# A change to a kernel

A Trainium2 kernel in raw Bass. Each change is traced through the code before it is run; then its result is given, and at the end why.

## The inputs

From the reference program:

~~~python
kernel_name = 'mk_gnn_ffn_d1_gnn_r32_d356f4'
~~~

The reference program's inputs, by name, type and shape:

~~~text
x: float32 [10000, 512]
src: int32 [10000]
dst: int32 [10000]
L0_gnn_W_self: float32 [3, 512, 512]
L0_gnn_W_neigh: float32 [3, 512, 512]
L0_gnn_b: float32 [3, 512]
L0_ffn_Wg: float32 [512, 8]
L0_ffn_W1: float32 [8, 512, 64]
L0_ffn_b1: float32 [8, 64]
L0_ffn_W2: float32 [8, 64, 512]
L0_ffn_b2: float32 [8, 512]
L0_ffn_ln_g: float32 [512]
L0_ffn_ln_b: float32 [512]
L0_ffn_out_g: float32 [512]
L0_ffn_out_b: float32 [512]
~~~

## The kernel

This version passes the check below. Parts that the changes do not touch are left out, as marked.

~~~python
from contextlib import ExitStack
import concourse.bass as bass
from concourse import mybir
ALU = mybir.AluOpType
ACT = mybir.ActivationFunctionType
AX = mybir.AxisListType
F32 = mybir.dt.float32
F16 = mybir.dt.float16
I32 = mybir.dt.int32
U32 = mybir.dt.uint32
P = 128
N = 10000
E = 10000
D = 512
KC = D // P
LAYERS = 3
EXPERTS = 8
HIDDEN = 64
EPT = P - 1
T = -(-E // EPT)
TN = -(-N // P)
# ... lines 22 to 27 stand in the diff
CARRY = 2.0 ** 14
WUP = 2.0 ** 12
LN_UP = 2.0 ** 10
H_UP = 2.0 ** 14
FF_UP = 2.0 ** 13
Y_LN, Y_H = 2.0 ** 8, 2.0 ** 13
ROOT_D = 22.63
class Tile:
    def __init__(self, U, j, k, run=0):
        self.U, self.j, self.k, self.run = U, j, k, run
    def __add__(self, n):
        return Tile(self.U, self.j, self.k + n, self.run)
    @property
    def t(self):
        return self.j * self.U + self.k
    @property
    def n(self):
        return self.t + self.run * T
    def slot(self, ring):
        return self.k % ring
# ... lines 48 to 68 stand in the diff
def hold(eng, done, *waits):
    for _, n in waits:
        if not isinstance(n, int):
            eng.lower_val(n)
    eng.wait_ge(done, 1)
    for sem, n in waits:
        if not (isinstance(n, int) and n <= 0):
            eng.wait_ge(sem, n)
class NaturalSems:
    def __init__(self, sem):
# ... lines 79 to 92 left out
        self.ylo = sem("p0_ylo")
        self.sp = sem("p0_own")
        self.sev = sem("p0_self")
# ... lines 96 to 123 left out
        self.ylo = sem("ylo")
        self.sp = sem("own")
        self.sev = sem("self")
# ... lines 127 to 173 left out
def build(nc, x, src, dst, W_self, W_neigh, b, Wg, W1, b1, W2, b2, ln_g, ln_b, out_g, out_b, out):
    with ExitStack() as ctx:
# ... lines 176 to 179 left out
        def sem(name):
            return ctx.enter_context(nc.semaphore(name))
# ... lines 182 to 186 left out
        info = dram("node_info", [N, 2], F32)
        table = dram("slot_table", [SLOTS, 2], F32)
# ... lines 189 to 192 left out
        raw = sb("raw", [P, 2, KC, D])
        sq = sb("sq", [P, KC, D])
        ups = sb("ups", [P, 16])
        downs = sb("downs", [P, 16])
        nrm = sb("nrm", [P, 16])
        cmax = sb("cmax", [P, 16])
# ... lines 199 to 212 left out
        small = sb("small", [P, 16])
        ones = sb("ones", [P, P])
        iden = sb("iden", [P, P])
# ... lines 216 to 220 left out
        edge_no = sb("edge_no", [P, EPT])
        node_no_i = sb("node_no_i", [NP_, NF], I32)
        node_no = sb("node_no", [NP_, NF])
        tile128 = sb("tile128", [P, 1])
        rowval = sb("rowval", [P, 1])
        halfpow = sb("halfpow", [P, 2])
        mhalf2 = sb("mhalf2", [P, 2])
        expo = sb("expo", [P, 1], U32)
        colT = sb("colT", [P, T])
        srcT = sb("srcT", [P, T], U32)
        pinT = sb("pinT", [P, T], U32)
        poutT = sb("poutT", [P, T], U32)
        invdeg = sb("invdeg", [P, T])
        invs = sb("invs", [P, LAYERS, T])
# ... lines 235 to 239 left out
        X = [sb(f"X{i}", [P, D]) for i in range(2)]
        R = [sb(f"R{i}", [P, D]) for i in range(2)]
        RR = [sb(f"RR{i}", [P, D]) for i in range(2)]
        junk = sb("junk", [P, D])
        HH = [sb(f"HH{i}", [P, 2, D], F16) for i in range(2)]
        HT = [sb(f"HT{i}", [P, 2, KC, P], F16) for i in range(2)]
# ... lines 246 to 261 left out
        psA = [ps(f"psA{i}", [P, D]) for i in range(2)]
        psT = [ps(f"psT{i}", [P, 2, KC, P], F16) for i in range(2)]
        psY = [ps(f"psY{i}", [P, D]) for i in range(2)]
        psS = [ps(f"psS{i}", [P, D]) for i in range(2)]
# ... lines 266 to 271 stand in the diff
        s_cn = sem("s_cn")
        s_cmax = sem("s_cmax")
        s_nrm = sem("s_nrm")
# ... lines 275 to 283 left out
        s_epad = sem("s_epad")
        s_eload = sem("s_eload")
        s_tab = sem("s_tab")
        s_tabp = sem("s_tabp")
        s_infoz = sem("s_infoz")
        s_sc = [sem(f"s_scat{i}") for i in range(2)]
        s_nload = sem("s_nload")
        s_tload = sem("s_tload")
        s_tinit = sem("s_tinit")
        s_scat_in = sem("s_scat_in")
        s_scat_cp = sem("s_scat_cp")
        s_tables = sem("s_tables")
        def view(at, parts, n, dt=F32):
            v = area[0:parts, at:at + n]
            return v if dt is F32 else v.bitcast(dt)
        eDi, eNi, eSi = (view(P * i, T, EPT, I32) for i in range(3))
        eD, eN, eL, eCS, eEX, eM, eT1 = (view(P * (3 + i), T, P) for i in range(7))
        eCOL, eSLOT, eDEG, eDST, eSRC, eSC = (view(P * (10 + i), T, P) for i in range(6))
        pm_row = view(P * 16, 1, P)
        pm_col = view(P * 17, T, 2)
        dstT = view(P * 18, P, 80, U32)
        infoT = view(P * 19, P, 160).rearrange("p (t two) -> p t two", two=2)
        cpI = [view(P * (21 + i), P, 8, U32) for i in range(2)]
        cpV = [view(P * (21 + i) + 16, P, 16).rearrange("p (t two) -> p t two", two=2) for i in range(2)]
        zero = view(P * 23, NP_, 2 * NF)
        tinit = view(P * 25, T, 2 * P).rearrange("p (k two) -> p k two", two=2)
        stot = view(P * 27, T, 1)
        smat = view(P * 28, T, NP_)
        iu = view(P * 29, T, 2 * T)
        NB = 0
        nI = view(NB, NP_, 2 * NF).rearrange("p (k two) -> p k two", two=2)
        nZ, nCZ, nR, nSL, nDG = (view(NB + P * (2 + i), NP_, NF) for i in range(5))
        Fj = view(NB + P * 7, NP_, T)
        S1 = view(NB + P * 8, NP_, T)
        slotT = view(P * 9, P, 80, U32)
        ndT = view(P * 10, P, 160).rearrange("p (t two) -> p t two", two=2)
        tI = view(P * 12, T, 2 * P).rearrange("p (k two) -> p k two", two=2)
        tA = view(P * 14, T, P)
# ... lines 322 to 328 stand in the diff
        CG, CB = 8, 9
        FINAL = 10
        NPREP = 10
        ctx.enter_context(nc.allow_non_contiguous_dma(reason="the layernorm's gain and bias, as columns"))
        block = ctx.enter_context(nc.Block())
        EX_ = EXPERTS
# ... lines 335 to 337 left out
        def ring(at, n):
# ... lines 339 to 346 left out
        FH = [rawf[:, D * (2 + i):D * (3 + i)].bitcast(F16).rearrange("p (a n) -> p a n", a=2) for i in range(2)]
# ... lines 348 to 362 left out
        psG = psA[1]
        psO = psS[0]
        psW = psS[1][:, :].bitcast(F16)
        def products(eng, acc, lhs, w, stop=True):
            n = 0
            for c in range(KC):
                for a, bpart in ((0, 0), (0, 1), (1, 0)):
                    mm = eng.matmul(acc, lhs[:, a, c, :], w[:, bpart, c, :], start=(n == 0),
                                    stop=(stop and n == 3 * KC - 1))
                    n += 1
# ... lines 373 to 378 stand in the diff
                sp.dma_start(bias[:, l, :], b[l, :].partition_broadcast(P)).then_inc(s_bload, 16)
            sp.dma_start(b1b[:, :], b1.rearrange("e h -> (e h)").partition_broadcast(P)).then_inc(s_bload, 16)
            sp.dma_start(ogb[:, :], out_g.partition_broadcast(P)).then_inc(s_bload, 16)
            sp.dma_start(obb[:, :], out_b.partition_broadcast(P)).then_inc(s_bload, 16)
# ... lines 383 to 394 stand in the diff
                    sp.wait_ge(s_whi, m - 1)
                to = raw[:, m % 2, :, :]
                if name == "w1":
                    for c in range(KC):
                        sp.dma_start(to[:, c, :].rearrange("p (e h) -> p e h", e=EX_),
                                     W1[:, c * P:(c + 1) * P, :].rearrange("e p h -> p e h")).then_inc(s_wload[m % 2], 16)
                elif name == "w2":
                    w2f = W2.rearrange("e h d -> (e h) d")
                    for c in range(KC):
                        sp.dma_start(to[:, c, :], w2f[c * P:(c + 1) * P, :]).then_inc(s_wload[m % 2], 16)
                else:
# ... lines 406 to 414 stand in the diff
                rows = P if not (isinstance(t.t, int) and t.t == TN - 1) else NLAST
                sp.dma_start(X[t.slot(2)][0:rows, :], x[bass.ds(t.t * P, rows), :]).then_inc(s.x[t.slot(2)], 16)
            def store(t):
                rows = P if not (isinstance(t.t, int) and t.t == TN - 1) else NLAST
                sp.wait_ge(s.yhi, (t + 1).n)
                sp.wait_ge(s.ylo, (t + 1).n)
                sp.dma_start(Yd[0][bass.ds(t.t * P, rows), :], YB[t.slot(2)][0:rows, :]).then_inc(s.ys[t.slot(2)], 16)
                sp.wait_ge(s.sev, (t + 1).n)
                sp.dma_start(Sd0[bass.ds(t.t * P, rows), :], SB[t.slot(2)][0:rows, :]).then_inc(s.s2[t.slot(2)], 16)
            run_tiles(sp, 2, TN, [(4, load_x), (0, store)])
            for l in (1, 2):
# ... lines 426 to 430 left out
                def load_self(t, s=s, l=l):
                    after(sp, s.r, (t + -1).n)
                    sp.dma_start(Sl[t.slot(2)][:, :], Sd[l - 1][bass.ds(t.t * P, P), :]).then_inc(s.xs[t.slot(2)], 16)
                def store_self(t, s=s, l=l):
                    sp.wait_ge(s.sev, (t + 1).n)
                    sp.dma_start(Sd[l][bass.ds(t.t * P, P), :], SB[t.slot(2)][:, :]).then_inc(s.s2[t.slot(2)], 16)
# ... lines 437 to 443 left out
            def load_self3(t):
                after(sp, s.r, (t + -1).n)
                sp.dma_start(Sl[t.slot(2)][:, :], Sd[2][bass.ds(t.t * P, P), :]).then_inc(s.xs[t.slot(2)], 16)
            run_tiles(sp, 8, T, [(6, load_self3)], 2)
        @block.gpsimd
        def _(pool):
            node_limit = pool.alloc_register("node_limit")
            slot_limit = pool.alloc_register("slot_limit")
# ... lines 452 to 454 left out
            def link(ins):
                n[0] += 1
                ins.then_inc(s_pl, 1)
                pool.wait_ge(s_pl, n[0])
            pool.memset(ones[:, :], 1.0).then_inc(s_const, 1)
# ... lines 460 to 465 left out
            link(pool.iota(iota_i[:, 0:P], [[1, P]], base=0, channel_multiplier=0))
            link(pool.iota(iota_i[:, P:2 * P], [[EPT, P]], base=0, channel_multiplier=0))
            link(pool.iota(iota_i[:, 2 * P:2 * P + EPT], [[1, EPT]], base=1, channel_multiplier=EPT))
            link(pool.iota(iota_i[:, 3 * P - 1:3 * P], [[1, 1]], base=0, channel_multiplier=P))
            link(pool.iota(node_no_i[:, :], [[1, NF]], base=0, channel_multiplier=NF))
            link(pool.memset(rowval[:, :], 1.0))
            link(pool.memset(rowval[0:1, :], CARRY))
            link(pool.memset(halfpow[:, 0:1], 0.5))
            link(pool.memset(halfpow[:, 1:2], -0.5))
# ... lines 475 to 517 stand in the diff
                U = 4
                last = ph[l - 1]
                tiles = TN if l == 1 else T
                for i in range(2):
                    pool.wait_ge(last.ys[i], (2 if l == 3 else 1) * 16 * ((tiles + 1 - i) // 2))
                    if l == 1:
                        pool.wait_ge(last.s2[i], 16 * ((tiles + 1 - i) // 2))
                def gather(t, s=s, l=l):
                    i = t.slot(GRING)
                    after(pool, s.agg, (t + (1 - GRING)).n)
                    pool.tensor_copy(idx[0][i][:, :], srcT[:, bass.ds(t.t, 1)]).then_inc(s.idx, 1)
                    hold(pool, s_const, (s.idx, (t + 1).n))
                    pool.indirect_dma_start(G[i][:, :], None, Yd[l - 1][:, :],
                                            bass.IndirectOffsetOnAxis(ap=idx[0][i][:, 0:1], axis=0),
                                            bounds_check=node_limit, oob_is_err=False).then_inc(s.g[i], 16)
                def by_node(t, s=s, l=l):
# ... lines 534 to 540 left out
                    pool.tensor_copy(idx[1][i][:, :], pinT[:, bass.ds(t.t, 1)]).then_inc(done, 1)
                    to, frm = (Sl[i], Sd0) if l == 1 else (X[i], x)
                    hold(pool, s_const, (done, (own + 1).n))
                    pool.indirect_dma_start(to[:, :], None, frm[:, :],
                                            bass.IndirectOffsetOnAxis(ap=idx[1][i][:, 0:1], axis=0),
                                            bounds_check=node_limit, oob_is_err=False
                                            ).then_inc((s.x if l == 1 else s.xg)[i], 16)
                def norm(t, s=s, l=l):
# ... lines 549 to 554 left out
                    pool.tensor_tensor(scl[:, i:i + 1], ssm[:, i:i + 1], halfpow[:, 1:2], ALU.pow).then_inc(s.sc, 1)
                def put_y(t, s=s, l=l):
                    i = t.slot(2)
                    if not (isinstance(t.t, int) and t.t < 2):
                        pool.wait_ge(s.ys[i], (t + -2).landed(2))
                    pool.tensor_copy(idx[2][i][:, :], poutT[:, bass.ds(t.t, 1)]).then_inc(s.idx_out, 1)
# ... lines 561 to 570 left out
            def own(t):
                return Tile(t.U, t.j, t.k)
# ... lines 573 to 614 left out
        def _(act):
# ... lines 616 to 680 left out
            def own(t):
                return Tile(t.U, t.j, t.k)
# ... lines 683 to 729 left out
        def _(dve):
            n = [0]
            def link(ins):
                n[0] += 1
                ins.then_inc(s_dv, 1)
                dve.wait_ge(s_dv, n[0])
            dve.memset(eDi, -1).then_inc(s_epad, 1)
            dve.memset(eNi, -1).then_inc(s_epad, 1)
            dve.memset(eSi, 0).then_inc(s_epad, 1)
            dve.memset(zero, 0.0).then_inc(s_infoz, 1)
            link(dve.memset(tinit[:, :, 0:1], BIG))
            dve.memset(tinit[:, :, 1:2], 1.0).then_inc(s_infoz, 1)
            dve.wait_ge(s_const, 2)
# ... lines 743 to 747 left out
            link(dve.tensor_copy(node_no[:, :], node_no_i[:, :]))
            link(dve.tensor_reduce(small[0:24, 0:1], iden[0:24, 8:16], AX.X, ALU.add))
            dve.tensor_scalar(rowmask[:, :], small[0:24, 0:1], -1.0, 1.0, ALU.mult, ALU.add).then_inc(s_constv, 1)
            def scales(c, k):
                dve.wait_ge(s_nrm, k)
                if c == C["w1"]:
                    link(dve.tensor_reduce(small[:, 2:3], b1b[:, :], AX.X, ALU.max, apply_absolute_value=True))
                    link(dve.tensor_scalar(nrm[:, c:c + 1], small[:, 2:3], 1.0 / 32, nrm[:, c:c + 1], ALU.mult, ALU.max))
                bits = nrm[:, c:c + 1].bitcast(U32)
                link(dve.tensor_scalar(expo[:, :], bits, 0x7F800000, None, ALU.bitwise_and))
# ... lines 758 to 763 stand in the diff
            dve.tensor_scalar(small[:, 0:1], ones[:, 0:1], 1.0, None, ALU.mult).then_inc(s_bm, 1)
            for m, name in enumerate(NAMES):
                w = raw[:, m % 2, :, :]
                dve.wait_ge(s_wload[m % 2], 64 * (m // 2 + 1))
                if name == "w1":
                    dve.wait_ge(s_ffb, 1)
                    dve.tensor_tensor(b1b[:, :], psA[1][:, :], b1b[:, :], ALU.add).then_inc(s_b1done, 1)
                    dve.wait_ge(s_b1done, 1)
                    dve.wait_ge(s_ffb, 2)
                    link(dve.tensor_copy(bgb[:, :], psA[1][:, 0:EX_]))
                    for c in range(KC):
                        link(dve.tensor_scalar(w[:, c, :], w[:, c, :], gcol[:, c:c + 1], None, ALU.mult))
                    dve.tensor_scalar(small[:, 0:1], ones[:, 0:1], 1.0, None, ALU.mult).then_inc(s_wgain, 1)
                    for c in range(KC):
                        link(dve.tensor_scalar(wgs[:, c, :], wgr[:, c, :], gcol[:, c:c + 1], None, ALU.mult))
                    dve.tensor_scalar(small[:, 0:1], ones[:, 0:1], 1.0, None, ALU.mult).then_inc(s_wgain, 1)
                dve.wait_ge(s_cn, m + 1)
                link(dve.tensor_reduce(cmax[:, m:m + 1], psA[0][:, :], AX.X, ALU.max))
                dve.tensor_scalar(cmax[:, m:m + 1], cmax[:, m:m + 1], 1e-30, None, ALU.max).then_inc(s_cmax, 1)
# ... lines 783 to 785 left out
                dve.scalar_tensor_tensor(WT[name][:, 1, :, :].rearrange("p c n -> p (c n)"),
                                         w.rearrange("p c n -> p (c n)"), ups[:, m:m + 1],
                                         WT[name][:, 0, :, :].rearrange("p c n -> p (c n)"),
                                         ALU.mult, ALU.subtract).then_inc(s_wlo, 1)
            dve.wait_ge(s_cn, 9)
            link(dve.tensor_reduce(cmax[:, CG:CG + 1], psA[0][:, 0:EX_], AX.X, ALU.max))
            dve.tensor_scalar(cmax[:, CG:CG + 1], cmax[:, CG:CG + 1], 1e-30, None, ALU.max).then_inc(s_cmax, 1)
# ... lines 793 to 812 left out
            for c in (CG, c1, C["s0"]):
                link(dve.tensor_scalar(downs[:, c:c + 1], downs[:, c:c + 1], 1.0 / LN_UP, None, ALU.mult))
            for name in ("s1", "s2"):
                c = C[name]
                link(dve.tensor_scalar(downs[:, c:c + 1], downs[:, c:c + 1], 1.0 / H_UP, None, ALU.mult))
            link(dve.tensor_scalar(b2h, b2r[:, :], ups[0:24, c2:c2 + 1], None, ALU.mult))
            lo24 = sq[0:24, 1, :]
            hi24 = sq[0:24, 2, :]
            link(dve.scalar_tensor_tensor(lo24, b2r[:, :], ups[0:24, c2:c2 + 1], b2h, ALU.mult, ALU.subtract))
# ... lines 822 to 866 stand in the diff
            dve.wait_ge(s_nload, 16)
            link(dve.tensor_scalar(nZ, nI[:, :, 0], 0.0, None, ALU.is_equal))
            link(dve.tensor_tensor_scan(nCZ, ones[0:NP_, 0:NF], nZ, 0.0, ALU.mult, ALU.add))
            dve.tensor_copy(small[0:NP_, 5:6], nCZ[:, NF - 1:NF]).then_inc(s_tab, 1)
            dve.wait_ge(s_tabp, 4)
            link(dve.tensor_copy(small[0:NP_, 6:7], psA[1][0:NP_, 0:1]))
            link(dve.tensor_scalar(S1, psA[1][0:NP_, 1:1 + T], 1.0, None, ALU.add))
# ... lines 874 to 907 stand in the diff
                dve.wait_ge(s.x[i], t.landed(2))
                after(dve, s.rr, (t + -1).n)
                dve.bn_stats(st6[:, :], X[i][:, :]).then_inc(s.r, 1)
                hold(dve, s_const, (s.r, (t + 1).n))
# ... lines 912 to 914 left out
                dve.tensor_scalar(ssm[:, i:i + 1], mv[:, i, 1:2], LN_EPS, None, ALU.add).then_inc(s.ss, 1)
            def norm0(t):
# ... lines 917 to 926 left out
            def turn(t, l):
                s = ph[l]
                i = t.slot(2)
                dve.wait_ge(s.tr, (t + 1).n)
                after(dve, s.sp, (t + -1).n)
                dve.tensor_copy(HT[i][:, :, :, :], psT[i][:, :, :, :]).then_inc(s.ht, 1)
            def ylo(t, l):
                s = ph[l]
                i = t.slot(2)
                dve.wait_ge(s.yhi, (t + 1).n)
                k = Y_LN / (WUP * LN_UP) if l == 0 else Y_H / (WUP * H_UP)
                dve.scalar_tensor_tensor(YB[i][:, D:2 * D], psY[i][:, :], k, YB[i][:, 0:D], ALU.mult, ALU.subtract
                                         ).then_inc(s.ylo, 1)
            def sev(t, l):
                s = ph[l]
                i = t.slot(2)
                dve.wait_ge(s.sp, (t + 1).n)
                if not (isinstance(t.t, int) and t.t < 2):
                    dve.wait_ge(s.s2[i], (t + -2).landed(2))
# ... lines 946 to 953 stand in the diff
                after(dve, s.agg, (t + (1 - GRING)).n)
                dve.tensor_scalar(Sm[i][:, :], iota_row[:, :], colT[:, bass.ds(t.t, 1)], rowval[:, 0:1],
                                  ALU.is_equal, ALU.mult).then_inc(s.smat, 1)
            def carry_lo(t, l):
                s = ph[l]
                i, o = t.slot(2), (t + 1).slot(GRING)
                if isinstance(t.t, int) and t.t == T - 1:
                    return
                dve.wait_ge(s.chi, (t + 1).n - t.run)
                dve.scalar_tensor_tensor(G[o][0:1, D:2 * D], psA[0 if l == 3 else i][0:1, :], 1.0 / CARRY,
                                         G[o][0:1, 0:D], ALU.mult, ALU.subtract).then_inc(s.clo, 1)
            def combine(t, l):
                s = ph[l]
                i = t.slot(2)
                if l == 1:
                    dve.wait_ge(s.x[i], t.landed(2))
                else:
                    dve.wait_ge(s.xs[i], Tile(t.U, t.j, t.k, l - 2).landed(2))
                dve.wait_ge(s.agg, (t + 1).n)
                after(dve, s.rr, (t + -1).n)
                dve.scalar_tensor_tensor(R[i][:, :], psA[0 if l == 3 else i][:, :], invs[:, l - 1, bass.ds(t.t, 1)],
                                         Sl[i][:, :], ALU.mult, ALU.add).then_inc(s.r, 1)
            def sum_squares(t, l):
# ... lines 977 to 979 left out
                dve.scalar_tensor_tensor(junk[:, :], R[i][:, :], 0.0, R[i][:, :], ALU.max, ALU.mult,
                                         accum_out=ss[:, i:i + 1]).then_inc(s.dv2, 1)
# ... lines 982 to 988 left out
            def hlo(t, l):
# ... lines 990 to 992 left out
                dve.scalar_tensor_tensor(HH[i][:, 1, :], RR[i][:, :], scl[:, i:i + 1], HH[i][:, 0, :],
                                         ALU.mult, ALU.subtract).then_inc(s.hlo, 1)
# ... lines 995 to 1000 left out
            def own(t):
                return Tile(t.U, t.j, t.k)
# ... lines 1003 to 1119 left out
            def flo(t):
# ... lines 1121 to 1123 left out
                dve.scalar_tensor_tensor(FH[i][:, 1, :], HS[i], ups[:, CB:CB + 1], FH[i][:, 0, :],
                                         ALU.mult, ALU.subtract).then_inc(f3.hlo, 1)
# ... lines 1126 to 1139 left out
            def z_eps(t):
# ... lines 1141 to 1144 left out
                dve.tensor_scalar(zv[:, i:i + 1], zm[:, i, 1:2], LN_EPS, None, ALU.add).then_inc(f3.zv, 1)
# ... lines 1146 to 1150 left out
            def result(t):
# ... lines 1152 to 1156 left out
                if not (isinstance(t.t, int) and t.t < 2):
                    dve.wait_ge(f3.out[i], (t + -2).landed(2))
                dve.scalar_tensor_tensor(OUT[i], Z[i], zr[:, i:i + 1], X2[t.slot(8)], ALU.mult, ALU.add
                                         ).then_inc(f3.o, 1)
            run_tiles(dve, 8, T, [
# ... lines 1162 to 1164 left out
                (3, x2_eps), (-4, zf), (-1, both_hot), (3, x2_inverse), (6, lambda t: one_hot(t, 3)),
                (-4, z_stats), (-1, hot_difference), (3, inner_var), (4, lambda t: sum_floor(t, 3)), (-2, flo),
                (-4, z_mean_var), (-1, confidences), (2, xlo), (-4, z_eps), (-1, conf_hi), (-4, z_gain),
                (-1, conf_lo)], 2)
# ... lines 1169 to 1176 stand in the diff
                    for c in range(KC):
                        mm = pe.matmul(psA[1][:, :], bmat[:, c, :], raw[:, m % 2, c, :], start=(c == 0), stop=(c == KC - 1))
                    mm.then_inc(s_ffb, 1)
                    pe.wait_ge(s_b1done, 1)
                    for c in range(KC):
                        mm = pe.matmul(psA[1][:, 0:EX_], bmat[:, c, :], wgr[:, c, :], start=(c == 0), stop=(c == KC - 1))
                    mm.then_inc(s_ffb, 1)
                pe.wait_ge(s_sq, m + 1)
                after(pe, s_cmax, m)
                for c in range(KC):
                    mm = pe.matmul(psA[0][:, :], ones[:, :], sq[:, c, :], start=(c == 0),
                                   stop=(c == KC - 1 and name != "w2"))
                if name == "w2":
                    pe.wait_ge(s_sqb, 1)
                    mm = pe.matmul(psA[0][:, :], ones[0:EX_, :], sqb2[:, :], start=False, stop=True)
                mm.then_inc(s_cn, 1)
            pe.wait_ge(s_sq, 9)
            pe.wait_ge(s_cmax, 8)
            for c in range(KC):
# ... lines 1196 to 1223 stand in the diff
                pe.wait_ge(s.hhi, (t + 1).n)
                pe.wait_ge(s.hlo, (t + 1).n)
                after(pe, s.ht, (t + -1).n)
                for a in range(2):
                    for c in range(KC):
                        mm = pe.transpose(psT[i][:, a, c, :], HH[i][:, a, c * P:(c + 1) * P], iden16[:, :])
                mm.then_inc(s.tr, 1)
            def neigh(t, l):
                s = ph[l]
                i = t.slot(2)
                pe.wait_ge(s.ht, (t + 1).n)
                after(pe, s.ylo, (t + -1).n)
                products(pe, psY[i][:, :], HT[i], WT[f"n{l}"]).then_inc(s.y, 1)
            def own(t, l):
                s = ph[l]
# ... lines 1239 to 1245 stand in the diff
                g = t.slot(GRING)
                pe.wait_ge(s.g[g], t.landed(GRING))
                pe.wait_ge(s.smat, (t + 1).n)
                if isinstance(t.t, int) and t.t == 0:
                    pe.wait_ge(s.c0, t.run + 1)
                else:
                    pe.wait_ge(s.clo, t.n - t.run)
# ... lines 1253 to 1260 left out
            def own(t):
                return Tile(t.U, t.j, t.k)
            def up(t):
# ... lines 1264 to 1270 left out
                mm = products(pe, psG[:, 0:EX_], HT[i], wg16.rearrange("p c (a e) -> p a c e", a=2))
                mm.then_inc(f3.pre, 1)
            def turn_h(t):
# ... lines 1274 to 1281 left out
                for a in range(2):
                    for c in range(KC):
                        mm = pe.transpose(psH[:, a, c, :], FH[i][:, a, c * P:(c + 1) * P], iden16[:, :])
                mm.then_inc(f3.th2, 1)
            def turn_x(t):
# ... lines 1287 to 1291 left out
                for a in range(2):
                    for c in range(KC):
                        mm = pe.transpose(psX[:, a, c, :], HH[i][:, a, c * P:(c + 1) * P], iden16[:, :])
# ... lines 1295 to 1324 left out
~~~

## The check

Each version is built for the chip and then run in the instruction-level simulator with its race detector on. The run must end, and the outputs must be finite and agree with the reference within bounds. A version can fail by a data race, a semaphore race, a deadlock, NaN or inf, wrong values, a read of memory that it has not written, or a refusal by the build. The simulator fills memory that was never written with NaN and refuses most reads of bytes that still belong to an earlier tile.

## Change 1, to the kernel above

~~~diff
--- before.py
+++ after.py
@@ -22,6 +22,7 @@
 NLAST = N - (TN - 1) * P
 NP_, NF = 80, N // 80
 SLOTS = T * P
+STEP_SLOTS, STEP_SCATTER, STEP_TABLES = 4, 34, 58
 GRING = 4
 BIG = float(1 << 20)
 LN_EPS = 1e-5
@@ -48,21 +49,28 @@
     def landed(self, ring):
         before = self.run * ((T + ring - 1 - self.k % ring) // ring)
         return 16 * (self.j * (self.U // ring) + self.k // ring + 1 + before)
+def run_steps(eng, U, tiles, stages, begin, end, run=0):
+    offs = [o for o, _ in stages]
+    first = U if min(offs) >= 0 else U * (-(-(2 - min(offs)) // U))
+    last = first + (tiles - 1 - max(max(offs), 0) - first) // U * U
+    lo, hi = max(first, -(-begin // U) * U), min(last, end // U * U)
+    def step(j, k, peeled):
+        for off, f in stages:
+            if not peeled or 0 <= k + off < tiles:
+                f(Tile(U, j, k + off, run))
+    if hi - lo < 2 * U:
+        lo = hi = end
+    for t in range(begin, lo):
+        step(0, t, True)
+    if lo < hi:
+        with eng.Fori(lo // U, hi // U) as j:
+            for k in range(U):
+                step(j, k, False)
+    for t in range(hi, end):
+        step(0, t, True)
 def run_tiles(eng, U, tiles, stages, run=0):
     offs = [o for o, _ in stages]
-    lo = U if min(offs) >= 0 else U * (-(-(2 - min(offs)) // U))
-    trips = (tiles - 1 - max(max(offs), 0) - lo) // U
-    def step(j, k, first, last):
-        for off, f in stages:
-            if first is None or 0 <= first + off < tiles:
-                f(Tile(U, j, k + off, run))
-    for t in range(-max(max(offs), 0), lo):
-        step(0, t, t, None)
-    with eng.Fori(lo // U, lo // U + trips) as j:
-        for k in range(U):
-            step(j, k, None, None)
-    for t in range(lo + U * trips, tiles - min(min(offs), 0)):
-        step(0, t, t, None)
+    run_steps(eng, U, tiles, stages, -max(max(offs), 0), tiles - min(min(offs), 0), run)
 def after(eng, sem, n):
     if not (isinstance(n, int) and n <= 0):
         eng.wait_ge(sem, n)
@@ -266,6 +274,7 @@
         s_const = sem("s_const")
         s_constv = sem("s_constv")
         s_wload = [sem(f"s_wload{i}") for i in range(2)]
+        s_free = sem("s_free")
         s_sq = sem("s_sq")
         s_sqb = sem("s_sqb")
         s_b1done = sem("s_b1done")
@@ -322,7 +331,6 @@
         tB = view(P * 15, T, P)
         permf = view(P * 16, P, T)
         degf = view(P * 17, P, T)
-        cube = raw.rearrange("p a c n -> p (a c n)")
         M_OF = {"n0": (W_neigh, 0), "s0": (W_self, 0), "n1": (W_neigh, 1), "s1": (W_self, 1),
                 "n2": (W_neigh, 2), "s2": (W_self, 2)}
         C = {n: i for i, n in enumerate(NAMES)}
@@ -373,6 +381,15 @@
             return mm
         @block.sync
         def _(sp):
+            sp.wait_ge(s_epad, 3)
+            full = (E // EPT) * EPT
+            for to, frm, count in ((eDi, dst, E), (eSi, src, E), (eNi, dst[1:E], E - 1)):
+                sp.dma_start(to[0:T - 1, :], frm[0:full].rearrange("(t k) -> t k", k=EPT)).then_inc(s_eload, 16)
+                sp.dma_start(to[T - 1:T, 0:count - full], frm[full:count].rearrange("(a k) -> a k", a=1)
+                             ).then_inc(s_eload, 16)
+            sp.wait_ge(s_infoz, 2)
+            sp.dma_start(info.rearrange("(p k) two -> p (k two)", p=NP_), zero).then_inc(s_tinit, 16)
+            sp.dma_start(table.rearrange("(p k) two -> p k two", p=T), tinit).then_inc(s_tinit, 16)
             sp.dma_start(bcol[:, :], ln_b.rearrange("(c p) -> p c", p=P)).then_inc(s_bload, 16)
             sp.dma_start(gcol[:, :], ln_g.rearrange("(c p) -> p c", p=P)).then_inc(s_bload, 16)
             for l in range(LAYERS):
@@ -383,12 +400,6 @@
             sp.dma_start(wgr[:, :, :], Wg.rearrange("(c p) e -> p c e", p=P)).then_inc(s_bload, 16)
             for i in range(3):
                 sp.dma_start(b2r[EX_ * i:EX_ * (i + 1), :], b2[:, :]).then_inc(s_bload, 16)
-            sp.wait_ge(s_epad, 3)
-            full = (E // EPT) * EPT
-            for to, frm, count in ((eDi, dst, E), (eSi, src, E), (eNi, dst[1:E], E - 1)):
-                sp.dma_start(to[0:T - 1, :], frm[0:full].rearrange("(t k) -> t k", k=EPT)).then_inc(s_eload, 16)
-                sp.dma_start(to[T - 1:T, 0:count - full], frm[full:count].rearrange("(a k) -> a k", a=1)
-                             ).then_inc(s_eload, 16)
             for m, name in enumerate(NAMES):
                 if m >= 2:
                     sp.wait_ge(s_wlo, m - 1)
@@ -406,9 +417,6 @@
                     w, l = M_OF[name]
                     for c in range(KC):
                         sp.dma_start(to[:, c, :], w[l, c * P:(c + 1) * P, :]).then_inc(s_wload[m % 2], 16)
-            sp.wait_ge(s_infoz, 2)
-            sp.dma_start(info.rearrange("(p k) two -> p (k two)", p=NP_), zero).then_inc(s_tinit, 16)
-            sp.dma_start(table.rearrange("(p k) two -> p k two", p=T), tinit).then_inc(s_tinit, 16)
             s = ph[0]
             def load_x(t):
                 after(sp, s.rr, (t + -1).n)
@@ -475,43 +483,46 @@
             link(pool.memset(mhalf2[:, :], -0.5))
             link(pool.memset(rowmask[:, :], 1.0))
             pool.memset(rowmask[0:1, :], 1.0).then_inc(s_const, 1)
-            for m in range(NPREP - 1):
-                pool.wait_ge(s_cmax, m + 1)
-                pool.tensor_tensor(nrm[:, m:m + 1], cmax[:, m:m + 1], halfpow[:, 0:1], ALU.pow).then_inc(s_nrm, 1)
-            def scatter_pass(index, value, to, limit, rows, base):
-                def one(g, i, landed, copied):
-                    if landed is not None:
-                        pool.wait_ge(s_sc[i], landed)
-                    pool.tensor_copy(cpI[i][0:rows, :], index[0:rows, bass.ds(g * 8, 8)]).then_inc(s_scat_cp, 1)
-                    pool.tensor_copy(cpV[i][0:rows, :, :], value[0:rows, bass.ds(g * 8, 8), :]).then_inc(s_scat_cp, 1)
-                    hold(pool, s_const, (s_scat_cp, copied))
-                    for k in range(8):
-                        pool.indirect_dma_start(
-                            to[:, :], bass.IndirectOffsetOnAxis(ap=cpI[i][0:rows, k:k + 1], axis=0),
-                            cpV[i][0:rows, k, :], None, bounds_check=limit, oob_is_err=False).then_inc(s_sc[i], 16)
-                one(0, 0, None if base == 0 else base * 5 * 128, base * 20 + 2)
-                one(1, 1, None if base == 0 else base * 5 * 128, base * 20 + 4)
-                with pool.Fori(1, 5) as j:
-                    one(j * 2, 0, base * 5 * 128 + j * 128, base * 20 + j * 4 + 2)
-                    one(j * 2 + 1, 1, base * 5 * 128 + j * 128, base * 20 + j * 4 + 4)
+            def columns(index, value, to, limit, rows, i, at, count, copied):
+                pool.tensor_copy(cpI[i][0:rows, 0:count], index[0:rows, bass.ds(at, count)]).then_inc(s_scat_cp, 1)
+                pool.tensor_copy(cpV[i][0:rows, 0:count, :], value[0:rows, bass.ds(at, count), :]
+                                 ).then_inc(s_scat_cp, 1)
+                hold(pool, s_const, (s_scat_cp, copied))
+                for k in range(count):
+                    pool.indirect_dma_start(
+                        to[:, :], bass.IndirectOffsetOnAxis(ap=cpI[i][0:rows, k:k + 1], axis=0),
+                        cpV[i][0:rows, k, :], None, bounds_check=limit, oob_is_err=False).then_inc(s_sc[i], 16)
             pool.wait_ge(s_tinit, 32)
             pool.wait_ge(s_scat_in, 1)
-            scatter_pass(dstT, infoT, info, node_limit, P, 0)
+            for g in range(10):
+                if g >= 2:
+                    pool.wait_ge(s_sc[g % 2], 128 * (g // 2))
+                columns(dstT, infoT, info, node_limit, P, g % 2, 8 * g, 8, 2 * (g + 1))
+                if g < NPREP - 1:
+                    pool.wait_ge(s_cmax, g + 1)
+                    pool.tensor_tensor(nrm[:, g:g + 1], cmax[:, g:g + 1], halfpow[:, 0:1], ALU.pow).then_inc(s_nrm, 1)
             for i in range(2):
                 pool.wait_ge(s_sc[i], 640)
             pool.dma_start(nI, info.rearrange("(p k) two -> p k two", p=NP_)).then_inc(s_nload, 16)
-            pool.wait_ge(s_scat_in, 2)
-            scatter_pass(slotT, ndT, table, slot_limit, NF, 1)
-            for i in range(2):
-                pool.wait_ge(s_sc[i], 1280)
-            pool.dma_start(tI, table.rearrange("(p k) two -> p k two", p=T)).then_inc(s_tload, 16)
             s = ph[0]
             def dev0(t):
                 pool.wait_ge(s.ss, (t + 1).n)
                 after(pool, s.rr, (t + -1).n)
                 pool.tensor_tensor(scl[:, t.slot(2):t.slot(2) + 1], ssm[:, t.slot(2):t.slot(2) + 1],
                                    halfpow[:, 1:2], ALU.pow).then_inc(s.sc, 1)
-            run_tiles(pool, 2, TN, [(3, dev0)])
+            def slot_columns(t):
+                g = t + -STEP_SCATTER
+                i = t.slot(2)
+                pool.wait_ge(s_sc[i], 640 if isinstance(g.t, int) and g.t < 2 else (g + -2).landed(2) * 4 + 640)
+                columns(slotT, ndT, table, slot_limit, NF, i, g.t * 4, 4, g.t * 2 + 22)
+            run_steps(pool, 2, TN, [(3, dev0)], -3, STEP_SCATTER)
+            pool.wait_ge(s_scat_in, 2)
+            run_steps(pool, 2, TN, [(3, dev0), (0, slot_columns)], STEP_SCATTER, STEP_SCATTER + 2)
+            run_steps(pool, 2, TN, [(3, dev0), (0, slot_columns)], STEP_SCATTER + 2, STEP_SCATTER + 20)
+            for i in range(2):
+                pool.wait_ge(s_sc[i], 1280)
+            pool.dma_start(tI, table.rearrange("(p k) two -> p k two", p=T)).then_inc(s_tload, 16)
+            run_steps(pool, 2, TN, [(3, dev0)], STEP_SCATTER + 20, TN)
             pool.wait_ge(s_tables, 1)
             for l in (1, 2, 3):
                 s = ph[l]
@@ -758,6 +769,45 @@
                 link(dve.tensor_scalar(downs[:, c:c + 1], expo[:, :].bitcast(F32), 0.5 / WUP, None, ALU.mult))
                 link(dve.tensor_scalar(ups[:, c:c + 1].bitcast(U32), expo[:, :], 0x7F800000, None, ALU.bitwise_xor))
                 return dve.tensor_scalar(ups[:, c:c + 1], ups[:, c:c + 1], WUP, None, ALU.mult)
+            dve.wait_ge(s_eload, 96)
+            r1 = slice(0, EPT)
+            link(dve.tensor_copy(eD[:, r1], eDi))
+            link(dve.tensor_copy(eN[:, r1], eNi))
+            link(dve.tensor_copy(eSRC[:, 1:P], eSi))
+            link(dve.memset(eSRC[:, 0:1], 0.0))
+            link(dve.tensor_tensor(eL[:, r1], eD[:, r1], eN[:, r1], ALU.not_equal))
+            link(dve.tensor_tensor_scan(eCS[:, r1], ones[0:T, r1], eL[:, r1], 0.0, ALU.mult, ALU.add))
+            link(dve.tensor_copy(stot, eCS[:, EPT - 1:EPT]))
+            link(dve.tensor_tensor(eEX[:, r1], eCS[:, r1], eL[:, r1], ALU.subtract))
+            link(dve.tensor_scalar(eT1[:, r1], eEX[:, r1], stot, None, ALU.is_lt))
+            link(dve.scalar_tensor_tensor(eCOL[:, 1:P], eEX[:, r1], 1.0, eT1[:, r1], ALU.add, ALU.mult))
+            link(dve.tensor_copy(eCOL[:, 0:1], eCOL[:, 1:2]))
+            link(dve.tensor_tensor(eM[:, r1], eL[:, r1], edge_no[0:T, :], ALU.mult))
+            link(dve.memset(eSC[:, 0:1], 0.0))
+            link(dve.tensor_tensor_scan(eSC[:, 1:P], eM[:, r1], eM[:, r1], 0.0, ALU.max, ALU.max))
+            dve.tensor_copy(pm_col[:, 0:1], eSC[:, P - 1:P]).then_inc(s_tab, 1)
+            dve.wait_ge(s_tabp, 1)
+            link(dve.tensor_copy(eT1[0:1, 0:T], psA[1][0:1, 0:T]))
+            link(dve.memset(pm_row[0:1, 0:1], 0.0))
+            dve.tensor_tensor_scan(pm_row[0:1, 1:T + 1], eT1[0:1, 0:T], eT1[0:1, 0:T], 0.0, ALU.max, ALU.max
+                                   ).then_inc(s_tab, 1)
+            dve.wait_ge(s_tabp, 2)
+            link(dve.tensor_copy(pm_col[:, 1:2], psA[1][0:T, 0:1]))
+            link(dve.tensor_scalar(eT1[:, r1], eSC[:, 0:EPT], pm_col[:, 1:2], None, ALU.max))
+            link(dve.tensor_tensor(eDEG[:, 1:P], edge_no[0:T, :], eT1[:, r1], ALU.subtract))
+            link(dve.memset(eDEG[:, 0:1], 1.0))
+            link(dve.tensor_scalar(eSLOT[:, :], eCOL[:, :], tile128[0:T, 0:1], None, ALU.add))
+            link(dve.scalar_tensor_tensor(eDST[:, 1:P], eD[:, r1], -BIG, eL[:, r1], ALU.add, ALU.mult))
+            link(dve.memset(eDST[:, 0:1], 0.0))
+            dve.tensor_scalar(eDST[:, :], eDST[:, :], BIG, None, ALU.add).then_inc(s_tab, 1)
+            dve.wait_ge(s_tabp, 3)
+            link(dve.memset(dstT[:, 79:80].bitcast(I32), int(BIG)))
+            link(dve.memset(infoT[:, 79:80, :], 0.0))
+            link(dve.tensor_copy(colT[:, :], psA[1][:, 0:T]))
+            link(dve.tensor_copy(infoT[:, 0:T, 0], psA[1][:, T:2 * T]))
+            link(dve.tensor_copy(infoT[:, 0:T, 1], psA[1][:, 2 * T:3 * T]))
+            link(dve.tensor_copy(dstT[:, 0:T], psA[1][:, 3 * T:4 * T]))
+            dve.tensor_copy(srcT[:, :], psA[1][:, 4 * T:5 * T]).then_inc(s_scat_in, 1)
             dve.wait_ge(s_bload, 16 * 12)
             for c in range(KC):
                 link(dve.tensor_scalar(bmat[:, c, :], ones[:, :], bcol[:, c:c + 1], None, ALU.mult))
@@ -822,45 +872,6 @@
             link(dve.tensor_scalar(hi24, b2h, rowmask[:, 0:1], None, ALU.mult))
             link(dve.tensor_scalar(small[0:24, 4:5], rowmask[:, 0:1], -1.0, 1.0, ALU.mult, ALU.add))
             link(dve.scalar_tensor_tensor(b2s[:, :], lo24, small[0:24, 4:5], hi24, ALU.mult, ALU.add))
-            dve.wait_ge(s_eload, 96)
-            r1 = slice(0, EPT)
-            link(dve.tensor_copy(eD[:, r1], eDi))
-            link(dve.tensor_copy(eN[:, r1], eNi))
-            link(dve.tensor_copy(eSRC[:, 1:P], eSi))
-            link(dve.memset(eSRC[:, 0:1], 0.0))
-            link(dve.tensor_tensor(eL[:, r1], eD[:, r1], eN[:, r1], ALU.not_equal))
-            link(dve.tensor_tensor_scan(eCS[:, r1], ones[0:T, r1], eL[:, r1], 0.0, ALU.mult, ALU.add))
-            link(dve.tensor_copy(stot, eCS[:, EPT - 1:EPT]))
-            link(dve.tensor_tensor(eEX[:, r1], eCS[:, r1], eL[:, r1], ALU.subtract))
-            link(dve.tensor_scalar(eT1[:, r1], eEX[:, r1], stot, None, ALU.is_lt))
-            link(dve.scalar_tensor_tensor(eCOL[:, 1:P], eEX[:, r1], 1.0, eT1[:, r1], ALU.add, ALU.mult))
-            link(dve.tensor_copy(eCOL[:, 0:1], eCOL[:, 1:2]))
-            link(dve.tensor_tensor(eM[:, r1], eL[:, r1], edge_no[0:T, :], ALU.mult))
-            link(dve.memset(eSC[:, 0:1], 0.0))
-            link(dve.tensor_tensor_scan(eSC[:, 1:P], eM[:, r1], eM[:, r1], 0.0, ALU.max, ALU.max))
-            dve.tensor_copy(pm_col[:, 0:1], eSC[:, P - 1:P]).then_inc(s_tab, 1)
-            dve.wait_ge(s_tabp, 1)
-            link(dve.tensor_copy(eT1[0:1, 0:T], psA[1][0:1, 0:T]))
-            link(dve.memset(pm_row[0:1, 0:1], 0.0))
-            dve.tensor_tensor_scan(pm_row[0:1, 1:T + 1], eT1[0:1, 0:T], eT1[0:1, 0:T], 0.0, ALU.max, ALU.max
-                                   ).then_inc(s_tab, 1)
-            dve.wait_ge(s_tabp, 2)
-            link(dve.tensor_copy(pm_col[:, 1:2], psA[1][0:T, 0:1]))
-            link(dve.tensor_scalar(eT1[:, r1], eSC[:, 0:EPT], pm_col[:, 1:2], None, ALU.max))
-            link(dve.tensor_tensor(eDEG[:, 1:P], edge_no[0:T, :], eT1[:, r1], ALU.subtract))
-            link(dve.memset(eDEG[:, 0:1], 1.0))
-            link(dve.tensor_scalar(eSLOT[:, :], eCOL[:, :], tile128[0:T, 0:1], None, ALU.add))
-            link(dve.scalar_tensor_tensor(eDST[:, 1:P], eD[:, r1], -BIG, eL[:, r1], ALU.add, ALU.mult))
-            link(dve.memset(eDST[:, 0:1], 0.0))
-            dve.tensor_scalar(eDST[:, :], eDST[:, :], BIG, None, ALU.add).then_inc(s_tab, 1)
-            dve.wait_ge(s_tabp, 3)
-            link(dve.memset(dstT[:, 79:80].bitcast(I32), int(BIG)))
-            link(dve.memset(infoT[:, 79:80, :], 0.0))
-            link(dve.tensor_copy(colT[:, :], psA[1][:, 0:T]))
-            link(dve.tensor_copy(infoT[:, 0:T, 0], psA[1][:, T:2 * T]))
-            link(dve.tensor_copy(infoT[:, 0:T, 1], psA[1][:, 2 * T:3 * T]))
-            link(dve.tensor_copy(dstT[:, 0:T], psA[1][:, 3 * T:4 * T]))
-            dve.tensor_copy(srcT[:, :], psA[1][:, 4 * T:5 * T]).then_inc(s_scat_in, 1)
             link(dve.tensor_scalar(smat, ones[0:T, 0:NP_], stot, None, ALU.mult))
             link(dve.tensor_copy(iu[:, 0:T], iden[0:T, 0:T]))
             link(dve.tensor_copy(iu[:, T:2 * T], upper[0:T, 0:T]))
@@ -874,34 +885,6 @@
             link(dve.tensor_tensor(Fj, iota127[0:NP_, 0:T], psA[1][0:NP_, 1 + T:1 + 2 * T], ALU.subtract))
             link(dve.tensor_tensor(nR, nCZ, nZ, ALU.subtract))
             link(dve.tensor_scalar(nR, nR, small[0:NP_, 6:7], None, ALU.add))
-            for q in range(NF // 25):
-                cq = cube[0:NP_, 0:25 * T].rearrange("p (k t) -> p k t", t=T)
-                rq = nR[:, q * 25:(q + 1) * 25].unsqueeze(2).to_broadcast([NP_, 25, T])
-                link(dve.tensor_tensor(cq, rq, Fj.unsqueeze(1).to_broadcast([NP_, 25, T]), ALU.is_ge))
-                link(dve.tensor_tensor(cq, cq, S1.unsqueeze(1).to_broadcast([NP_, 25, T]), ALU.mult))
-                link(dve.tensor_reduce(nSL[:, q * 25:(q + 1) * 25], cq, AX.X, ALU.add))
-            link(dve.tensor_tensor(nSL, nSL, nR, ALU.add))
-            link(dve.tensor_tensor(nSL, nSL, nZ, ALU.mult))
-            link(dve.tensor_tensor(nSL, nSL, nI[:, :, 0], ALU.add))
-            dve.tensor_scalar(nDG, nI[:, :, 1], 1.0, None, ALU.max).then_inc(s_tab, 1)
-            dve.wait_ge(s_tabp, 5)
-            link(dve.tensor_copy(slotT[0:NF, :], psA[1][0:NF, 0:NP_]))
-            link(dve.tensor_copy(ndT[0:NF, :, 0], psA[1][0:NF, NP_:2 * NP_]))
-            dve.tensor_copy(ndT[0:NF, :, 1], psA[1][0:NF, 2 * NP_:3 * NP_]).then_inc(s_scat_in, 1)
-            dve.wait_ge(s_tload, 16)
-            link(dve.tensor_copy(tA, tI[:, :, 0]))
-            dve.tensor_copy(tB, tI[:, :, 1]).then_inc(s_tab, 1)
-            dve.wait_ge(s_tabp, 6)
-            link(dve.tensor_copy(permf, psA[1][:, 0:T]))
-            link(dve.tensor_copy(degf, psA[1][:, T:2 * T]))
-            link(dve.tensor_copy(poutT[:, :], permf))
-            link(dve.scalar_tensor_tensor(pinT[:, :], permf, float(N), permf, ALU.is_lt, ALU.mult))
-            link(dve.reciprocal(invdeg[:, :], degf))
-            for l in range(LAYERS):
-                c = C[f"n{l}"]
-                link(dve.tensor_scalar(invs[:, l, :], invdeg[:, :], downs[:, c:c + 1],
-                                       WUP / (Y_LN if l == 0 else Y_H), ALU.mult, ALU.mult))
-            dve.tensor_scalar(small[:, 0:1], ones[:, 0:1], 1.0, None, ALU.mult).then_inc(s_tables, 1)
             s = ph[0]
             def stats0(t):
                 i = t.slot(2)
@@ -946,8 +929,50 @@
                 c = C[f"s{l}"]
                 dve.scalar_tensor_tensor(SB[i][:, :], psS[i][:, :], downs[:, c:c + 1], bias[:, l, :],
                                          ALU.mult, ALU.add).then_inc(s.sev, 1)
-            run_tiles(dve, 2, TN, [(2, norm0), (0, lambda t: ylo(t, 0)), (1, lambda t: turn(t, 0)),
-                                   (3, stats0), (0, lambda t: sev(t, 0))])
+            def free_slots(t):
+                for c in range(5):
+                    at = bass.ds((t + -STEP_SLOTS).t * 5 + c, 1)
+                    dve.scalar_tensor_tensor(junk[0:NP_, c * T:(c + 1) * T], Fj, nR[:, at], S1, ALU.is_le, ALU.mult,
+                                             accum_out=nSL[:, at]).then_inc(s_free, 1)
+            def slots_by_node():
+                dve.wait_ge(s_free, NF)
+                link(dve.tensor_tensor(nSL, nSL, nR, ALU.add))
+                link(dve.tensor_tensor(nSL, nSL, nZ, ALU.mult))
+                link(dve.tensor_tensor(nSL, nSL, nI[:, :, 0], ALU.add))
+                dve.tensor_scalar(nDG, nI[:, :, 1], 1.0, None, ALU.max).then_inc(s_tab, 1)
+            def slots_turned():
+                dve.wait_ge(s_tabp, 5)
+                link(dve.tensor_copy(slotT[0:NF, :], psA[1][0:NF, 0:NP_]))
+                link(dve.tensor_copy(ndT[0:NF, :, 0], psA[1][0:NF, NP_:2 * NP_]))
+                dve.tensor_copy(ndT[0:NF, :, 1], psA[1][0:NF, 2 * NP_:3 * NP_]).then_inc(s_scat_in, 1)
+            def slot_table_loaded():
+                dve.wait_ge(s_tload, 16)
+                link(dve.tensor_copy(tA, tI[:, :, 0]))
+                dve.tensor_copy(tB, tI[:, :, 1]).then_inc(s_tab, 1)
+            def tables():
+                dve.wait_ge(s_tabp, 6)
+                link(dve.tensor_copy(permf, psA[1][:, 0:T]))
+                link(dve.tensor_copy(degf, psA[1][:, T:2 * T]))
+                link(dve.tensor_copy(poutT[:, :], permf))
+                link(dve.scalar_tensor_tensor(pinT[:, :], permf, float(N), permf, ALU.is_lt, ALU.mult))
+                link(dve.reciprocal(invdeg[:, :], degf))
+                for l in range(LAYERS):
+                    c = C[f"n{l}"]
+                    link(dve.tensor_scalar(invs[:, l, :], invdeg[:, :], downs[:, c:c + 1],
+                                           WUP / (Y_LN if l == 0 else Y_H), ALU.mult, ALU.mult))
+                dve.tensor_scalar(small[:, 0:1], ones[:, 0:1], 1.0, None, ALU.mult).then_inc(s_tables, 1)
+            rows0 = [(2, norm0), (0, lambda t: ylo(t, 0)), (1, lambda t: turn(t, 0)), (3, stats0),
+                     (0, lambda t: sev(t, 0))]
+            run_steps(dve, 2, TN, rows0, -3, STEP_SLOTS)
+            run_steps(dve, 2, TN, rows0 + [(0, free_slots)], STEP_SLOTS, STEP_SLOTS + NF // 5)
+            slots_by_node()
+            run_steps(dve, 2, TN, rows0, STEP_SLOTS + NF // 5, STEP_SCATTER - 1)
+            slots_turned()
+            run_steps(dve, 2, TN, rows0, STEP_SCATTER - 1, STEP_TABLES)
+            slot_table_loaded()
+            run_steps(dve, 2, TN, rows0, STEP_TABLES, STEP_TABLES + 2)
+            tables()
+            run_steps(dve, 2, TN, rows0, STEP_TABLES + 2, TN)
             def one_hot(t, l):
                 s = ph[l]
                 i = t.slot(GRING)
@@ -1169,8 +1194,18 @@
         @block.tensor
         def _(pe):
             pe.wait_ge(s_const, 1)
+            pe.wait_ge(s_constv, 1)
+            def tp(o, i, rows):
+                return pe.transpose(o, i, iden[0:rows, 0:rows])
+            pe.wait_ge(s_tab, 1)
+            tp(psA[1][0:1, 0:T], pm_col[:, 0:1], T).then_inc(s_tabp, 1)
+            pe.wait_ge(s_tab, 2)
+            tp(psA[1][0:T, 0:1], pm_row[0:1, 0:T], 1).then_inc(s_tabp, 1)
+            pe.wait_ge(s_tab, 3)
+            for k, a in enumerate((eCOL, eSLOT, eDEG, eDST, eSRC)):
+                mm = tp(psA[1][:, k * T:(k + 1) * T], a, T)
+            mm.then_inc(s_tabp, 1)
             pe.wait_ge(s_bm, 1)
-            pe.wait_ge(s_constv, 1)
             for m, name in enumerate(NAMES):
                 if name == "w1":
                     pe.wait_ge(s_wload[m % 2], 64 * (m // 2 + 1))
@@ -1196,28 +1231,10 @@
                 mm = pe.matmul(psA[0][:, 0:EX_], ones[:, :], sq[:, 0, EX_ * c:EX_ * (c + 1)], start=(c == 0),
                                stop=(c == KC - 1))
             mm.then_inc(s_cn, 1)
-            def tp(o, i, rows):
-                return pe.transpose(o, i, iden[0:rows, 0:rows])
-            pe.wait_ge(s_tab, 1)
-            tp(psA[1][0:1, 0:T], pm_col[:, 0:1], T).then_inc(s_tabp, 1)
-            pe.wait_ge(s_tab, 2)
-            tp(psA[1][0:T, 0:1], pm_row[0:1, 0:T], 1).then_inc(s_tabp, 1)
-            pe.wait_ge(s_tab, 3)
-            for k, a in enumerate((eCOL, eSLOT, eDEG, eDST, eSRC)):
-                mm = tp(psA[1][:, k * T:(k + 1) * T], a, T)
-            mm.then_inc(s_tabp, 1)
             pe.wait_ge(s_tab, 4)
             pe.matmul(psA[1][0:NP_, 0:1], upper[0:NP_, 0:NP_], small[0:NP_, 5:6], start=True, stop=True)
             pe.matmul(psA[1][0:NP_, 1:1 + 2 * T], smat, iu, start=True, stop=True).then_inc(s_tabp, 1)
-            pe.wait_ge(s_tab, 5)
-            for k, a in enumerate((nSL, node_no[:, :], nDG)):
-                mm = tp(psA[1][0:NF, k * NP_:(k + 1) * NP_], a, NP_)
-            mm.then_inc(s_tabp, 1)
-            pe.wait_ge(s_tab, 6)
-            tp(psA[1][:, 0:T], tA, T)
-            tp(psA[1][:, T:2 * T], tB, T).then_inc(s_tabp, 1)
             pe.wait_ge(s_wlo, 8)
-            pe.wait_ge(s_tables, 1)
             def turn(t, l):
                 s = ph[l]
                 i = t.slot(2)
@@ -1239,7 +1256,17 @@
                 i = t.slot(2)
                 after(pe, s.sev, (t + -1).n)
                 products(pe, psS[i][:, :], HT[i], WT[f"s{l}"]).then_inc(s.sp, 1)
-            run_tiles(pe, 2, TN, [(0, lambda t: neigh(t, 0)), (1, lambda t: turn(t, 0)), (0, lambda t: own(t, 0))])
+            rows0 = [(0, lambda t: neigh(t, 0)), (1, lambda t: turn(t, 0)), (0, lambda t: own(t, 0))]
+            run_steps(pe, 2, TN, rows0, -1, STEP_SCATTER - 2)
+            pe.wait_ge(s_tab, 5)
+            for k, a in enumerate((nSL, node_no[:, :], nDG)):
+                mm = tp(psA[1][0:NF, k * NP_:(k + 1) * NP_], a, NP_)
+            mm.then_inc(s_tabp, 1)
+            run_steps(pe, 2, TN, rows0, STEP_SCATTER - 2, STEP_TABLES + 1)
+            pe.wait_ge(s_tab, 6)
+            tp(psA[1][:, 0:T], tA, T)
+            tp(psA[1][:, T:2 * T], tB, T).then_inc(s_tabp, 1)
+            run_steps(pe, 2, TN, rows0, STEP_TABLES + 1, TN)
             def aggregate(t, l):
                 s = ph[l]
                 i = t.slot(2)
~~~

### Trace

1. The hunks in order:
 - Constants `STEP_SLOTS, STEP_SCATTER, STEP_TABLES = 4, 34, 58`.
 - `run_steps` splits a tile loop at any begin and end.
 - New semaphore `s_free`; `cube` (over `raw`) goes.
 - SP: the edge loads and the `info`/`table` fills come first.
 - Pool: `scatter_pass` becomes `columns`. The `nrm` powers interleave with pass one, and pass two runs inside phase 0.
 - DVE: edge work goes ahead of the weights. The cube becomes `free_slots` (`junk`, `nSL`), and the table work is spread over phase 0.
 - PE: transposes into `psA[1]` move, and `pe.wait_ge(s_tables, 1)` goes.

2. Does `run_steps` keep every old loop? The old `lo` and `trips` equal `first` and `(last - first) // U`. With U=2, TN=79 and offsets 0..3, first=2 and last=2+(73//2)*2=74.
 - DVE -3..4 has hi-lo=2<4, so it is all peeled. 4..29 peels nothing ahead, runs `Fori(2, 14)` and peels 28.
 - 29..33 is peeled. 33..58 peels 33, then loops 34..57. 58..60 is peeled. 60..79 loops to 73, then peels 74..78.
 - Each index occurs once, and tile 78 with its short row count stays an integer.
 - PE has max offset 1, so last=76; its ranges -1..32, 32..59 and 59..79 join.
 - With U=8, T=79 and offsets 6 and -5, the bounds give many trips, as before.

3. SP start. `s_epad` 3 and `s_infoz` 2 come from DVE memsets ahead of `dve.wait_ge(s_const, 2)`, so nothing waits in a circle. `s_eload` still totals 96 and `s_tinit` 32. The `s_bload` wait is for its 12-DMA total, so its order is free.

4. Early edge work. DVE uses `edge_no`, `tile128` and `ones`. `iden` is read before the `s_constv` increment; the lines building `edge_no` and `tile128` are left out, at 743 to 747, and still stand ahead of the moved block. PE waits `s_constv` before using `iden`. `s_tab` 1, 2, 3 meet `s_tabp` 1, 2, 3 in both programs. The w1 matmul later overwrites `psA[1]`; PE first waits `s_bm`, incremented by DVE after its five copies. The Trainium skill gives VectorE a strict FIFO queue, and links in between wait on later DVE instructions.

5. Do views overwrite live data? `nI` at 0..250 covers `eDi`/`eNi`, read before `s_scat_in` 1. `nI` is loaded only after Pool has waited for that and for 640 on each scatter semaphore. `slotT` (1152) and `ndT` (1280..1440) replace `eT1`, `eCOL` and `eSLOT`; the PE reads of `eCOL` and `eSLOT` ended at `s_tabp` 3. `stot` (3456) survives until `smat`. `tI` covers 1536..1792 and `tA` starts at 1792. The declaration of `area` is left out, so an alias with a phase 0 buffer cannot be settled.

6. Pool pass one. g=0 and 1 go straight. g=2 waits 128, and g=9 waits 128*4=512 on slot 1. Each slot gets 5*128=640. Copies reach 20 at g=9. The nine `nrm` powers run at g=0..8. DVE needs them only after its edge block, which does not wait on `s_nrm`. The `cmax` reads keep their `s_cmax` wait.

7. Pool pass two. Step 34 gives g=0: wait 640, column 0, `copied` 22. Step 36 gives j=18, k=0; `g + -2` has k=-36, so landed is 16*(18-18+1)=16 and the wait is 704. For k=1, (-35)//2=-18, again 704. Step 53 has g=19: landed 144, wait 1216, columns 76..79, `copied` 60. Finally 640+10*64=1280, matching. One group per semaphore is in flight, so the DMA mixing of completions that the Trainium skill warns about is absent.

8. `free_slots`. Steps 4..28 are 25 trips of 5 columns: 0..4 at step 4, 60..64 at step 16, 120..124 at step 28. `s_free` reaches 125=`NF`, and `slots_by_node` waits for it before reading `nSL`. `(Fj <= nR) * S1`, summed, equals the old `nR >= Fj` form. `junk` columns run to 5*79=395 of 512. Is reuse of `junk` at the next step open? Between them, `stats0` holds on a later `s.r`, so the earlier writes have finished. `Fj`, `S1` and `nR` were linked. All operands start at partition 0 in SBUF. `accum_out` at a register-held column is new in form; a register-held scalar column is already used by `one_hot`.

9. Deadlock around `s_tab` 5. DVE signals after step 28, which needs PE step 28 and Pool `dev0(30)`; PE stops only after step 31 and Pool runs to step 33. PE steps up to 31 need DVE `turn(31)` and `norm0(32)`, both at DVE step 30, after the signal and before any wait for `s_tabp` 5. DVE step 32 needs PE step 32, beyond the transpose, which is already enabled. DVE then signals `s_scat_in` 2. Pool step 33 wants `stats0(36)` from DVE step 33, which follows `slots_turned` and needs no later Pool step. No cycle forms.

10. Around `s_tab` 6. Pool loads `tI` after step 53 and goes on. DVE waits `s_tload` after step 57, having needed `dev0(59)` at Pool step 56. PE steps up to 58 need `turn(58)` and `norm0(59)`, both at DVE step 57. DVE step 59 needs PE step 59, after the transposes, already released by `s_tab` 6. `tables()` then waits `s_tabp` 6. No cycle here either.

11. PSUM. The printed phase 0 stages use `psT`, `psY` and `psS`; `psA[1]` is touched only by table work, serialised by `s_tab`/`s_tabp`. Does the removed `s_tables` wait expose layer 1 `aggregate` on `psA[1]`? It waits `s.g`, whose gathers follow `pool.wait_ge(s_tables, 1)`, and the `s_tables` increment follows the linked `permf` and `degf` reads. Closed.

12. Weighing: counts, ranges and handshakes agree. The riskiest new access is `accum_out=nSL[:, at]` with its shared `junk`, closed by `dve.wait_ge(s_free, NF)` and the hold in `stats0`. What remains is a possible hidden alias of `area` or `junk` in phase 0, and build limits on registers. A pass is forecast.

Verdict before the run: it passes the check (chance of passing: 79 in 100).

### Result

The version passed the check.

## Why change 1 passed

A near version failed with a data race:

~~~text
RaceCondition: Single-core race (core 0)
WRITE(junk) without proper synchronization with prior op WRITE(junk) which is DVE instruction #220, but this WRITE is only synchronized with DVE instructions through #217.
[cut]
~~~

From that version to this one:

~~~diff
--- before.py
+++ after.py
@@ -933,5 +933,5 @@
                 for c in range(5):
                     at = bass.ds((t + -STEP_SLOTS).t * 5 + c, 1)
-                    dve.scalar_tensor_tensor(junk[0:NP_, 0:T], Fj, nR[:, at], S1, ALU.is_le, ALU.mult,
+                    dve.scalar_tensor_tensor(junk[0:NP_, c * T:(c + 1) * T], Fj, nR[:, at], S1, ALU.is_le, ALU.mult,
                                              accum_out=nSL[:, at]).then_inc(s_free, 1)
             def slots_by_node():
~~~

The place most easily broken is the scratch output of `free_slots`. Each trip issues five `scalar_tensor_tensor` instructions back to back on DVE, with no wait between them. Here call c writes `junk[0:NP_, c * T:(c + 1) * T]`. With T = 79 these are columns 0..78, 79..157, up to 316..394 of 512, so no two of the five overlap. Each also has its own `nSL` column.

The near version sent all five to `junk[0:NP_, 0:T]`. Its message reports WRITE(junk) against an earlier WRITE(junk), DVE instruction #220, with synchronization only through #217. The pair is likely two neighbouring calls of one trip; the message does not name the later one. The rule comes from the message: issue order on DVE does not count as synchronization for two writes of the same bytes. That nobody reads `junk` there does not excuse it.

Between trips the columns are reused. There `hold(dve, s_const, (s.r, (t + 1).n))` in `stats0` waits for a `bn_stats` issued after the previous trip's five calls. The near version had that hold and `dve.wait_ge(s_free, NF)` too, so neither covers the writes inside a trip. Whether the near version would harm a chip run: not run; its discarded products are never read.

The trace in hindsight. The forecast was right, but the decisive risk was only half closed. Step 8 counted "5*79=395 of 512" and asked about reuse "at the next step"; it never asked what orders the five writes within one trip. Step 12 is false in saying `junk` is "closed by `dve.wait_ge(s_free, NF)` and the hold in `stats0`": both stand in the failing near version, and the `c * T` offset is what separates the five writes. The loop splits, semaphore totals and deadlock walks in steps 2 to 11 recount correctly. The run settles, for the checker, step 5's doubt about `area`, left open because its declaration is left out, and step 12's doubts about aliases and registers.

To carry over. When a loop body issues several DVE instructions with a throwaway output and no wait or explicit drain between them, check that their output ranges are disjoint within one trip, and separately find the wait or explicit drain that orders reuse in the next trip.
